# Two-layer masked graph-attention transformer with layer norms and an MLP

A Trainium2 kernel in Tile, and a series of changes to it. Each change is traced through the code, then its result is given.

The `plain` path runs a software pipeline: each call of `period` advances up to five consecutive graphs, so layer 0 of one graph, its MLP, layer 1 of the graph before it and the loads of later graphs interleave in one written order. Scores are exponentiated on ScalarE without subtracting a maximum, multiplied by 0/1 masks on VectorE, and reduced on TensorE into weighted values (`product`) and row sums (`sums`), whose reciprocals `divide` applies. Tiles come from tagged pools with fixed buffer counts in SBUF, PSUM and DRAM, and dependencies tracked on each tile order the engines and DMA queues. Row sums and their reciprocals also accumulate in `total`; if its reduction is not below `LIMIT`, the `general` path recomputes every graph with a maximum-subtracted softmax.

## The inputs

The reference program's inputs, by name, type and shape:

~~~text
x: float32 [32, 512, 256]
adj: int32 [32, 512, 512]
L0_gnn_Wqkv: float32 [768, 256]
L0_gnn_bqkv: float32 [768]
L0_gnn_Wo: float32 [256, 256]
L0_gnn_bo: float32 [256]
L0_gnn_ln1_g: float32 [256]
L0_gnn_ln1_b: float32 [256]
L0_gnn_W1: float32 [1024, 256]
L0_gnn_b1: float32 [1024]
L0_gnn_W2: float32 [256, 1024]
L0_gnn_b2: float32 [256]
L0_gnn_ln2_g: float32 [256]
L0_gnn_ln2_b: float32 [256]
L1_gnn_Wq: float32 [256, 256]
L1_gnn_bq: float32 [256]
L1_gnn_Wk: float32 [256, 256]
L1_gnn_bk: float32 [256]
L1_gnn_Wv: float32 [256, 256]
L1_gnn_bv: float32 [256]
L1_gnn_Wo: float32 [256, 256]
L1_gnn_bo: float32 [256]
~~~

## The kernel

This version passes the check below.

~~~python
import math
from contextlib import ExitStack
import concourse.bass as bass
import concourse.tile as tile
from concourse import mybir
from concourse.masks import make_identity
from concourse._compat import with_exitstack
F32 = mybir.dt.float32
BF16 = mybir.dt.bfloat16
I32 = mybir.dt.int32
U16 = mybir.dt.uint16
AF = mybir.ActivationFunctionType
ALU = mybir.AluOpType
AX = mybir.AxisListType
PSUM = bass.MemoryType.PSUM
EPS = 1e-5
HEADS = 8
FAR = 2.0**120
LIMIT = 1e20
@with_exitstack
def kernel_body(ctx: ExitStack, tc: tile.TileContext, t: dict, out: bass.AP):
    nc = tc.nc
    x, adj = t["x"], t["adj"]
    B, N, D = x.shape
    P = 128
    NQ = N // P
    ND = D // P
    HD = D // HEADS
    HPC = P // HD
    DFF = t["L0_gnn_W1"].shape[1]
    NF = DFF // P
    SCALE = 1.0 / math.sqrt(HD)
    const = ctx.enter_context(tc.tile_pool(name="const", bufs=1))
    ctx.enter_context(nc.allow_non_contiguous_dma(reason="biases, once"))
    ident = const.tile([P, P], F32, name="ident")
    make_identity(nc, ident)
    ident_b = const.tile([P, P], BF16, name="ident_b")
    nc.vector.tensor_copy(ident_b, ident)
    neg_half = const.tile([P, NQ], F32, name="neg_half")
    nc.gpsimd.memset(neg_half, -0.5)
    ones = const.tile([P, HD], F32, name="ones")
    nc.gpsimd.memset(ones, 1.0)
    total = const.tile([P, N // HD], F32, name="total")
    nc.gpsimd.memset(total, 0.0)
    resident = []
    def weight(name):
        w = t[name]
        k, m = w.shape
        w_t = const.tile([P, k // P, m], F32, name=f"w_{name}")
        resident.append((w_t, w.rearrange("(c p) m -> p c m", p=P)))
        return w_t
    def spread(name, start=0, size=D):
        v = t[name]
        v_t = const.tile([P, size], F32, name=f"s_{name}")
        src = bass.AP(tensor=v.tensor, offset=v.offset + start, ap=[[0, P], [1, size]])
        resident.append((v_t, src))
        return v_t
    def column(name, start=0, size=D):
        v_t = const.tile([P, size // P], F32, name=f"c_{name}_{start}")
        resident.append((v_t, t[name][start : start + size].rearrange("(c p) -> p c", p=P)))
        return v_t
    wqkv = weight("L0_gnn_Wqkv")
    proj = [
        (
            [wqkv[:, :, i * D : (i + 1) * D] for i in range(3)],
            column("L0_gnn_bqkv", 0),
            column("L0_gnn_bqkv", D),
            column("L0_gnn_bqkv", 2 * D),
        )
    ]
    wo = [weight("L0_gnn_Wo")]
    bo = [spread("L0_gnn_bo")]
    w1, b1 = weight("L0_gnn_W1"), column("L0_gnn_b1", 0, DFF)
    w2, b2 = weight("L0_gnn_W2"), spread("L0_gnn_b2")
    g1, be1 = spread("L0_gnn_ln1_g"), spread("L0_gnn_ln1_b")
    g2, be2 = spread("L0_gnn_ln2_g"), spread("L0_gnn_ln2_b")
    proj.append(
        (
            [weight(f"L1_gnn_W{c}") for c in "qkv"],
            column("L1_gnn_bq"),
            column("L1_gnn_bk"),
            column("L1_gnn_bv"),
        )
    )
    wo.append(weight("L1_gnn_Wo"))
    bo.append(spread("L1_gnn_bo"))
    bov = [const.tile([P, D], F32, name=f"bov_{layer}") for layer in range(2)]
    def statistics(small, y, n):
        c = y.shape[1]
        mv = small.tile([P, c, 2], F32, tag="mv", name=f"mv_{n}")
        rs = small.tile([P, c], F32, tag="rs", name=f"rs_{n}")
        for i in range(c):
            st = small.tile([P, 6], F32, tag="st", name=f"st_{n}_{i}")
            nc.vector.bn_stats(st, y[:, i, :])
            nc.vector.bn_aggr(mv[:, i, :], st)
        nc.gpsimd.tensor_scalar(rs, mv[:, :, 1], EPS, None, ALU.add)
        nc.gpsimd.tensor_tensor(rs, rs, neg_half[:, :c], ALU.pow)
        return mv, rs
    def norm(small, dst, y, n):
        mv, rs = statistics(small, y, n)
        for i in range(y.shape[1]):
            nc.vector.tensor_scalar(
                dst[:, i, :], y[:, i, :], mv[:, i, 0:1], rs[:, i : i + 1], ALU.subtract, ALU.mult
            )
    def norm_affine(small, dst, y, g, b, n):
        mv, rs = statistics(small, y, n)
        for i in range(y.shape[1]):
            c = small.tile([P, D], F32, tag="cent", name=f"cent_{n}_{i}", bufs=2)
            nc.vector.scalar_tensor_tensor(c, y[:, i, :], mv[:, i, 0:1], g, ALU.subtract, ALU.mult)
            nc.vector.scalar_tensor_tensor(dst[:, i, :], c, rs[:, i : i + 1], b, ALU.mult, ALU.add)
    def plain(pools: ExitStack):
        work = pools.enter_context(tc.tile_pool(name="work", bufs=2))
        small = pools.enter_context(tc.tile_pool(name="small", bufs=4))
        ps_s = pools.enter_context(tc.tile_pool(name="ps_s", bufs=1, space=PSUM))
        ps_a = pools.enter_context(tc.tile_pool(name="ps_a", bufs=1, space=PSUM))
        ps_d = pools.enter_context(tc.tile_pool(name="ps_d", bufs=3, space=PSUM))
        hbm = pools.enter_context(tc.tile_pool(name="hbm", bufs=2, space=bass.MemoryType.DRAM))
        BEATS = ND * NQ
        def value_bias(layer):
            ps = ps_d.tile([P, D], F32, tag="d", name=f"psB_{layer}")
            bv = proj[layer][3]
            for k in range(ND):
                nc.tensor.matmul(
                    ps, bv[:, k : k + 1].to_broadcast([P, P]), wo[layer][:, k, :], start=(k == 0), stop=(k == ND - 1)
                )
            nc.vector.tensor_tensor(bov[layer], ps, bo[layer], ALU.add)
        def add_row(dst, row):
            nc.gpsimd.dma_start(out=dst, in_=row[:, None, :].to_broadcast([P, NQ, D]), accum_op=ALU.add)
        class Absent:
            def __getattr__(self, name):
                return lambda *args, **kw: None
        class Graph:
            def __init__(self, b):
                self.b = b
                self.mv, self.rs, self.pf, self.total = {}, {}, {}, {}
            def tile(self, tag, shape, dtype=F32, **kw):
                t = work.tile([P, *shape], dtype, tag=tag, name=f"{tag}_{self.b}", **kw)
                setattr(self, tag, t)
                return t
            def load(self):
                if not hasattr(self, "x"):
                    nc.sync.dma_start(out=self.tile("x", [NQ, D]), in_=x[self.b].rearrange("(c p) d -> p c d", p=P))
            def again(self):
                if not hasattr(self, "x1"):
                    nc.sync.dma_start(out=self.tile("x1", [NQ, D]), in_=x[self.b].rearrange("(c p) d -> p c d", p=P))
            def cast(self):
                if hasattr(self, "code"):
                    return
                self.code = hbm.tile([N, N], BF16, tag="code", name=f"code_{self.b}")
                nc.gpsimd.dma_start(
                    out=self.code.rearrange("(p c) k -> p (c k)", p=P),
                    in_=adj[self.b].rearrange("(p c) k -> p (c k)", p=P),
                )
            def entries(self):
                if hasattr(self, "m0"):
                    return
                nc.sync.dma_start(
                    out=self.tile("m0", [NQ, N], BF16), in_=self.code.rearrange("(c p) k -> p c k", p=P)
                )
                self.tile("m1", [NQ, N], BF16, bufs=3)
                for i in range(NQ):
                    nc.sync.dma_start_transpose(out=self.m1[:, i, :], in_=self.code[:, i * P : (i + 1) * P])
            def masks(self):
                nc.vector.tensor_tensor(self.m0, self.m0, self.m1, ALU.max)
                diagonal = self.m0.rearrange("p c (k q) -> p (c k) q", q=P)[:, :: NQ + 1, :]
                nc.vector.tensor_tensor(diagonal, diagonal, ident_b[:, None, :].to_broadcast([P, NQ, P]), ALU.max)
                nc.vector.tensor_scalar(self.m0, self.m0, 0.0, None, ALU.is_gt)
                nc.vector.tensor_scalar(self.m1, self.m1, 0.0, None, ALU.not_equal)
            def once(self):
                if self.b == 0:
                    value_bias(0)
            def once1(self):
                if self.b == 0:
                    value_bias(1)
            def residual(self):
                add_row(self.x1, bov[0])
                add_row(self.x, be2)
            def transpose(self, src, h):
                if h == 0:
                    self.tile("xT", [ND, N])
                ps = ps_d.tile([P, ND, 2 * P], F32, tag="d", name=f"psT_{self.b}_{h}")
                for c in range(ND):
                    for j in range(2):
                        nc.tensor.transpose(
                            ps[:, c, j * P : (j + 1) * P], src[:, 2 * h + j, c * P : (c + 1) * P], ident
                        )
                nc.scalar.copy(self.xT[:, :, h * 2 * P : (h + 1) * 2 * P], ps)
            def value(self, layer, h):
                if h == 0:
                    self.tile("v", [NQ, D])
                ps = ps_d.tile([P, 2, D], F32, tag="d", name=f"psV_{self.b}_{h}")
                for j in range(2):
                    at = slice((2 * h + j) * P, (2 * h + j + 1) * P)
                    for i in range(ND):
                        nc.tensor.matmul(
                            ps[:, j, :],
                            self.xT[:, i, at],
                            proj[layer][0][2][:, i, :],
                            start=(i == 0),
                            stop=(i == ND - 1),
                        )
                nc.scalar.copy(self.v[:, 2 * h : 2 * h + 2, :], ps)
            def query_key(self, layer, which, c, h=None):
                tag = ("qT", "kT")[which]
                dst = getattr(self, tag) if c or h else self.tile(tag, [ND, N])
                w, bias = proj[layer][0][which], proj[layer][1 + which]
                at = slice(0, N) if h is None else slice(h * 2 * P, (h + 1) * 2 * P)
                ps = ps_d.tile([P, at.stop - at.start], F32, tag="d", name=f"psQK_{self.b}_{which}_{c}_{h}")
                for i in range(ND):
                    nc.tensor.matmul(
                        ps, w[:, i, c * P : (c + 1) * P], self.xT[:, i, at], start=(i == 0), stop=(i == ND - 1)
                    )
                nc.scalar.activation(dst[:, c, at], ps, AF.Identity, bias=bias[:, c : c + 1])
            def scores(self, layer, k):
                if k == 0:
                    self.layer, self.p, self.acc = layer, {}, {}
                hg, kc = divmod(k, NQ)
                s = ps_s.tile([P, HPC, N], F32, tag="s", name=f"psS_{self.b}_{k}")
                for j in range(HPC):
                    at = slice(j * HD, (j + 1) * HD)
                    nc.tensor.matmul(
                        s[:, j, :], self.kT[at, hg, kc * P : (kc + 1) * P], self.qT[at, hg, :], start=True, stop=True
                    )
                p = work.tile([P, HPC, N], F32, tag="p", name=f"p_{self.b}_{k}", bufs=8)
                nc.scalar.activation(p, s, AF.Exp, scale=SCALE)
                self.p[k] = p
            def masked(self, layer, k):
                p, m = self.p[k], (self.m0, self.m1)[layer]
                nc.vector.tensor_tensor(p, p, m[:, k % NQ, None, :].to_broadcast([P, HPC, N]), ALU.mult)
            def product(self, k):
                hg, kc = divmod(k, NQ)
                if kc == 0:
                    self.acc[hg] = ps_a.tile([P, N], F32, tag="acc", name=f"psA_{self.b}_{hg}")
                for j in range(HPC):
                    h = hg * HPC + j
                    nc.tensor.matmul(
                        self.acc[hg][j * HD : (j + 1) * HD, :],
                        self.v[:, kc, h * HD : (h + 1) * HD],
                        self.p[k][:, j, :],
                        start=(kc == 0),
                        stop=(kc == NQ - 1),
                    )
                if kc == NQ - 1:
                    if hg == 0:
                        self.tile("cT", [ND, N], bufs=1)
                    nc.scalar.copy(self.cT[:, hg, :], self.acc[hg])
            def pair(self, k):
                if not self.final():
                    nc.gpsimd.dma_start(out=self.p[k], in_=self.p[k + 1], accum_op=ALU.add)
            def fold(self, dst, a, b):
                if not self.final():
                    nc.vector.tensor_tensor(self.p[dst], self.p[a], self.p[b], ALU.add)
            def final(self):
                return self.b == B - 1 and self.layer == 1
            def sums(self, k, hg, first=False, last=False):
                if first:
                    self.total[hg] = ps_d.tile([P, N], F32, tag="d", name=f"psR_{self.b}_{hg}")
                beats = [k]
                if self.final():
                    beats = range(hg * NQ, (hg + 1) * NQ) if last else []
                    first = True
                for i in beats:
                    for j in range(HPC):
                        nc.tensor.matmul(
                            self.total[hg][j * HD : (j + 1) * HD, :],
                            ones,
                            self.p[i][:, j, :],
                            start=first and i == beats[0],
                            stop=last and i == beats[-1],
                        )
            def divide(self, hg):
                sT = small.tile([P, N // HD, HD], F32, tag="sT", name=f"sT_{self.b}_{hg}", bufs=1)
                nc.vector.transpose(sT.rearrange("p a b -> p (a b)"), self.total[hg])
                r = small.tile([P, N // HD], F32, tag="r", name=f"r_{self.b}_{hg}")
                nc.vector.reciprocal(r, sT[:, :, 0])
                nc.gpsimd.tensor_tensor(total, total, sT[:, :, 0], ALU.add)
                nc.gpsimd.tensor_tensor(total, total, r, ALU.add)
                rT = small.tile([P, N], F32, tag="sT", name=f"rT_{self.b}_{hg}", bufs=1)
                nc.vector.transpose(rT, r[:, :, None].to_broadcast([P, N // HD, HD]))
                nc.vector.tensor_tensor(self.cT[:, hg, :], self.cT[:, hg, :], rT, ALU.mult)
            def statistics(self, y, n, i):
                if i == 0:
                    self.mv[n] = small.tile([P, NQ, 2], F32, tag=f"mv{n}", name=f"mv_{self.b}_{n}", bufs=2)
                    self.rs[n] = small.tile([P, NQ, 1], F32, tag=f"rs{n}", name=f"rs_{self.b}_{n}", bufs=2)
                st = small.tile([P, 6], F32, tag="st", name=f"st_{self.b}_{n}_{i}")
                nc.vector.bn_stats(st, y)
                nc.vector.bn_aggr(self.mv[n][:, i, :], st)
            def root(self, n, a, b):
                rs = self.rs[n][:, a:b, :]
                nc.gpsimd.tensor_scalar(rs, self.mv[n][:, a:b, 1:2], EPS, None, ALU.add)
                nc.gpsimd.tensor_tensor(rs, rs, neg_half[:, a:b, None], ALU.pow)
            def mean(self, n, i):
                return self.mv[n][:, i, 0:1]
            def affine(self, dst, y, g, b, n, i):
                c = small.tile([P, D], F32, tag="cent", name=f"cent_{self.b}_{n}_{i}", bufs=1)
                nc.vector.scalar_tensor_tensor(c, y, self.mean(n, i), g, ALU.subtract, ALU.mult)
                nc.vector.scalar_tensor_tensor(dst, c, self.rs[n][:, i, :], b, ALU.mult, ALU.add)
            def residual_statistics(self, psum, r, n, i):
                y = small.tile([P, D], F32, tag="y", name=f"y_{self.b}_{n}_{i}", bufs=4)
                nc.vector.tensor_tensor(y, psum, r[:, i, :], ALU.add)
                self.y[i] = y
                self.statistics(y, n, i)
            def project(self, layer, h):
                if h == 0:
                    self.y, self.po = {}, {}
                ps = ps_d.tile([P, 2, D], F32, tag="d", name=f"psO_{self.b}_{layer}_{h}")
                for j in range(2):
                    at = slice((2 * h + j) * P, (2 * h + j + 1) * P)
                    for k in range(ND):
                        nc.tensor.matmul(
                            ps[:, j, :], self.cT[:, k, at], wo[layer][:, k, :], start=(k == 0), stop=(k == ND - 1)
                        )
                self.po[h] = ps
            def out0(self, i):
                self.residual_statistics(self.po[i // 2][:, i % 2, :], self.x1, 1, i)
            def norm1(self, i):
                self.affine(self.x1[:, i, :], self.y.pop(i), g1, be1, 1, i)
            def hidden(self, h, f):
                if f == 0:
                    self.hT = getattr(self, "hT", {})
                    self.hT[h] = work.tile([P, NF, 2 * P], F32, tag="hT", name=f"hT_{self.b}_{h}", bufs=1)
                ps = ps_d.tile([P, 2, 2 * P], F32, tag="d", name=f"psH_{self.b}_{h}_{f}")
                for j in range(2):
                    at = slice((f + j) * P, (f + j + 1) * P)
                    for c in range(ND):
                        nc.tensor.matmul(
                            ps[:, j, :],
                            w1[:, c, at],
                            self.xT[:, c, h * 2 * P : (h + 1) * 2 * P],
                            start=(c == 0),
                            stop=(c == ND - 1),
                        )
                for j in range(2):
                    nc.scalar.activation(self.hT[h][:, f + j, :], ps[:, j, :], AF.Relu, bias=b1[:, f + j : f + j + 1])
            def residual1(self):
                add_row(self.x1, b2)
                self.tile("x2", [NQ, D])
            def residual2(self):
                add_row(self.x2, bov[1])
            def mlp(self, i):
                h, j = divmod(i, 2)
                ps = ps_d.tile([P, D], F32, tag="d", name=f"psF_{self.b}_{i}")
                for f in range(NF):
                    nc.tensor.matmul(
                        ps, self.hT[h][:, f, j * P : (j + 1) * P], w2[:, f, :], start=(f == 0), stop=(f == NF - 1)
                    )
                self.pf[i] = ps
            def out2(self, i):
                self.residual_statistics(self.pf[i], self.x1, 2, i)
            def norm2(self, i):
                z = small.tile([P, D], F32, tag="z", name=f"z_{self.b}_{i}", bufs=2)
                self.affine(z, self.y.pop(i), g2, self.x[:, i, :], 2, i)
                self.y[i] = z
                self.statistics(z, 3, i)
            def norm3(self, i):
                mean, rs = self.mean(3, i), self.rs[3][:, i, :]
                nc.vector.tensor_scalar(self.x2[:, i, :], self.y.pop(i), mean, rs, ALU.subtract, ALU.mult)
            def out1(self, i):
                self.residual_statistics(self.po[i // 2][:, i % 2, :], self.x2, 4, i)
            def offset(self, a, b):
                if a == 0:
                    self.ms = small.tile([P, NQ, 1], F32, tag="ms", name=f"ms_{self.b}", bufs=2)
                nc.vector.scalar_tensor_tensor(
                    self.ms[:, a:b, :], self.mv[4][:, a:b, 0:1], -1.0, self.rs[4][:, a:b, :], ALU.mult, ALU.mult
                )
            def norm4(self, i):
                nc.scalar.activation(
                    self.x2[:, i, :], self.y.pop(i), AF.Identity, bias=self.ms[:, i, :], scale=self.rs[4][:, i, :]
                )
            def store(self):
                nc.sync.dma_start(out=out[self.b].rearrange("(c p) d -> p c d", p=P), in_=self.x2)
        graphs = [Absent()] * 3 + [Graph(b) for b in range(B)] + [Absent()] * 4
        def period(a, b, c, d, e):
            a.product(7)
            c.scores(0, 0)
            a.fold(3, 6, 7)
            c.masked(0, 0)
            b.hidden(1, 0)
            b.hidden(1, 4)
            c.scores(0, 2)
            a.fold(3, 3, 4)
            b.hidden(1, 2)
            c.product(0)
            a.sums(3, 1, first=True, last=True)
            a.divide(1)
            c.masked(0, 2)
            c.scores(0, 4)
            b.hidden(1, 6)
            a.project(1, 0)
            a.out1(0)
            a.out1(1)
            c.scores(0, 1)
            a.project(1, 1)
            a.root(4, 0, 2)
            a.out1(2)
            a.out1(3)
            c.masked(0, 4)
            a.offset(0, 2)
            b.mlp(3)
            c.masked(0, 1)
            a.norm4(1)
            a.norm4(0)
            c.scores(0, 3)
            b.transpose(b.x2, 0)
            c.once()
            b.out2(3)
            b.mlp(2)
            c.scores(0, 5)
            c.product(1)
            c.product(2)
            c.residual()
            a.root(4, 2, 4)
            c.pair(0)
            b.root(2, 3, 4)
            c.masked(0, 3)
            b.out2(2)
            c.product(3)
            b.root(2, 2, 3)
            c.scores(0, 6)
            c.pair(2)
            b.norm2(3)
            b.query_key(1, 0, 0, 0)
            b.norm2(2)
            b.root(3, 3, 4)
            b.root(3, 2, 3)
            c.product(4)
            b.norm3(3)
            c.masked(0, 5)
            b.norm3(2)
            c.masked(0, 6)
            c.scores(0, 7)
            c.masked(0, 7)
            c.fold(2, 2, 0)
            c.fold(3, 6, 7)
            a.offset(2, 4)
            b.transpose(b.x2, 1)
            b.query_key(1, 1, 0, 0)
            b.value(1, 0)
            b.query_key(1, 0, 0, 1)
            c.pair(4)
            b.query_key(1, 1, 0, 1)
            b.scores(1, 0)
            c.product(5)
            c.fold(3, 3, 4)
            a.norm4(3)
            a.norm4(2)
            c.product(6)
            c.product(7)
            c.sums(2, 0, first=True, last=True)
            b.scores(1, 2)
            b.query_key(1, 0, 1)
            c.sums(3, 1, first=True, last=True)
            c.divide(0)
            c.divide(1)
            c.once1()
            b.scores(1, 1)
            b.query_key(1, 1, 1)
            b.residual2()
            c.project(0, 0)
            b.scores(1, 5)
            b.masked(1, 0)
            c.project(0, 1)
            c.out0(0)
            c.out0(1)
            b.masked(1, 1)
            c.root(1, 0, 2)
            b.value(1, 1)
            c.norm1(0)
            c.norm1(1)
            c.out0(3)
            c.out0(2)
            b.masked(1, 2)
            b.scores(1, 3)
            b.product(0)
            d.entries()
            a.store()
            b.product(1)
            c.transpose(c.x1, 0)
            b.pair(0)
            c.root(1, 2, 4)
            b.scores(1, 7)
            c.hidden(0, 0)
            c.hidden(0, 6)
            b.masked(1, 3)
            c.norm1(3)
            c.norm1(2)
            b.scores(1, 4)
            b.product(2)
            b.masked(1, 5)
            d.load()
            b.product(3)
            d.transpose(d.x, 0)
            d.again()
            b.pair(2)
            c.transpose(c.x1, 1)
            c.hidden(0, 4)
            d.transpose(d.x, 1)
            e.cast()
            c.residual1()
            d.value(0, 0)
            c.hidden(0, 2)
            d.value(0, 1)
            b.scores(1, 6)
            d.query_key(0, 1, 0)
            c.mlp(0)
            c.mlp(1)
            b.masked(1, 7)
            b.masked(1, 4)
            b.fold(2, 2, 0)
            b.masked(1, 6)
            d.masks()
            c.out2(0)
            c.out2(1)
            c.root(2, 0, 2)
            c.norm2(0)
            c.norm2(1)
            d.query_key(0, 1, 1)
            d.query_key(0, 0, 0)
            d.query_key(0, 0, 1)
            b.sums(2, 0, first=True, last=True)
            b.product(4)
            b.pair(4)
            b.product(5)
            b.divide(0)
            c.root(3, 0, 2)
            c.norm3(0)
            c.norm3(1)
            b.product(6)
        with tc.manual_schedule():
            first, second = graphs[3:5]
            first.load()
            for dst, src in resident[:4]:
                nc.sync.dma_start(out=dst, in_=src)
            first.cast()
            second.cast()
            first.entries()
            first.again()
            for dst, src in resident[4:6]:
                nc.sync.dma_start(out=dst, in_=src)
            second.load()
            second.again()
            second.entries()
            for dst, src in resident[6:]:
                nc.sync.dma_start(out=dst, in_=src)
            for k in range(-1, B + 2):
                period(*graphs[k + 1 : k + 6])
    with ExitStack() as pools:
        plain(pools)
    def general(pools: ExitStack):
        work = pools.enter_context(tc.tile_pool(name="g_work", bufs=1))
        small = pools.enter_context(tc.tile_pool(name="g_small", bufs=2))
        ps_s = pools.enter_context(tc.tile_pool(name="g_ps_s", bufs=1, space=PSUM))
        ps_t = pools.enter_context(tc.tile_pool(name="g_ps_t", bufs=2, space=PSUM))
        ps_a = pools.enter_context(tc.tile_pool(name="g_ps_a", bufs=1, space=PSUM))
        def plus_row(src, row, n):
            r = work.tile([P, NQ, D], F32, tag="xb", name=f"g_xb_{n}")
            nc.gpsimd.tensor_tensor(r, src, row[:, None, :].to_broadcast([P, NQ, D]), ALU.add)
            return r
        def transposed(src, n):
            r = work.tile([P, ND, N], F32, tag="xT", name=f"g_xT_{n}")
            for c in range(ND):
                ps = ps_t.tile([P, N], F32, tag="t", name=f"g_psT_{n}_{c}")
                for k in range(NQ):
                    nc.tensor.transpose(ps[:, k * P : (k + 1) * P], src[:, k, c * P : (c + 1) * P], ident)
                nc.scalar.copy(r[:, c, :], ps)
            return r
        def masks(a_t):
            m1 = work.tile([P, NQ, N], BF16, tag="m1", name="g_m1")
            nc.vector.tensor_scalar(m1, a_t, 0.0, -FAR, ALU.is_equal, ALU.mult)
            edge = work.tile([P, NQ, N], BF16, tag="edge", name="g_edge")
            nc.vector.tensor_scalar(edge, a_t, 0.0, None, ALU.is_gt)
            m0 = work.tile([P, NQ, N], BF16, tag="m0", name="g_m0")
            for i in range(NQ):
                ps = ps_t.tile([P, N], F32, tag="t", name=f"g_psM_{i}")
                here = slice(i * P, (i + 1) * P)
                nc.tensor.matmul(ps, ident_b, edge[:, i, :], start=True, stop=False)
                for k in range(NQ):
                    nc.tensor.matmul(ps[:, k * P : (k + 1) * P], edge[:, k, here], ident_b, start=False, stop=False)
                nc.tensor.matmul(ps[:, here], ident_b, ident_b, start=False, stop=True)
                nc.vector.tensor_scalar(m0[:, i, :], ps, 0.0, -FAR, ALU.is_equal, ALU.mult)
            return m0, m1
        def attention(xT, layer, mask, after):
            (wq, wk, wv), bq, bk, _ = proj[layer]
            n = f"g{layer}"
            qT = work.tile([P, ND, N], F32, tag="qT", name=f"qT_{n}")
            kT = work.tile([P, ND, N], F32, tag="kT", name=f"kT_{n}")
            v = work.tile([P, NQ, D], F32, tag="v", name=f"v_{n}")
            for c in range(ND):
                for dst, w, bias, scale in ((qT, wq, bq, SCALE), (kT, wk, bk, 1.0)):
                    ps = ps_t.tile([P, N], F32, tag="t", name=f"psQK_{n}_{c}")
                    for i in range(ND):
                        nc.tensor.matmul(
                            ps, w[:, i, c * P : (c + 1) * P], xT[:, i, :], start=(i == 0), stop=(i == ND - 1)
                        )
                    nc.vector.tensor_scalar(dst[:, c, :], ps, bias[:, c : c + 1], scale, ALU.add, ALU.mult)
            for c in range(NQ):
                ps = ps_t.tile([P, N], F32, tag="t", name=f"psV_{n}_{c}")
                for i in range(ND):
                    nc.tensor.matmul(
                        ps[:, :D], xT[:, i, c * P : (c + 1) * P], wv[:, i, :], start=(i == 0), stop=(i == ND - 1)
                    )
                nc.scalar.copy(v[:, c, :], ps[:, :D])
            for i in range(NQ):
                acc = ps_a.tile([P, D], F32, tag="a", name=f"psA_{n}_{i}")
                top = small.tile([P, HEADS], F32, tag="top", name=f"top_{n}_{i}")
                total = small.tile([P, HEADS], F32, tag="sum", name=f"sum_{n}_{i}")
                for h in range(HEADS):
                    at = slice((h % HPC) * HD, (h % HPC + 1) * HD)
                    s = ps_s.tile([P, N], F32, tag="s", name=f"psS_{n}_{i}_{h}")
                    nc.tensor.matmul(s, ident_b, mask[:, i, :], start=True, stop=False)
                    nc.tensor.matmul(
                        s, qT[at, h // HPC, i * P : (i + 1) * P], kT[at, h // HPC, :], start=False, stop=True
                    )
                    nc.vector.tensor_reduce(top[:, h : h + 1], s, AX.X, ALU.max, negate=True)
                    p = work.tile([P, N], F32, tag="p", name=f"p_{n}_{i}_{h}")
                    nc.scalar.activation(p, s, AF.Exp, bias=top[:, h : h + 1], accum_out=total[:, h : h + 1])
                    ps = ps_t.tile([P, N], F32, tag="t", name=f"psP_{n}_{i}_{h}")
                    for k in range(NQ):
                        nc.tensor.transpose(ps[:, k * P : (k + 1) * P], p[:, k * P : (k + 1) * P], ident)
                    pT = work.tile([P, N], F32, tag="pT", name=f"pT_{n}_{i}_{h}")
                    nc.scalar.copy(pT, ps)
                    for k in range(NQ):
                        nc.tensor.matmul(
                            acc[:, h * HD : (h + 1) * HD],
                            pT[:, k * P : (k + 1) * P],
                            v[:, k, h * HD : (h + 1) * HD],
                            start=(k == 0),
                            stop=(k == NQ - 1),
                        )
                rec = small.tile([P, HEADS], F32, tag="rec", name=f"rec_{n}_{i}")
                nc.vector.reciprocal(rec, total)
                c = small.tile([P, HEADS, HD], F32, tag="ctx", name=f"ctx_{n}_{i}")
                nc.vector.tensor_tensor(
                    c,
                    acc.rearrange("p (h d) -> p h d", d=HD),
                    rec[:, :, None].to_broadcast([P, HEADS, HD]),
                    ALU.mult,
                )
                cf = c.rearrange("p h d -> p (h d)")
                ps = ps_t.tile([P, N], F32, tag="t", name=f"psC_{n}_{i}")
                for k in range(ND):
                    nc.tensor.transpose(ps[:, k * P : (k + 1) * P], cf[:, k * P : (k + 1) * P], ident)
                cT = small.tile([P, D], F32, tag="ctxT", name=f"ctxT_{n}_{i}")
                nc.scalar.copy(cT, ps[:, :D])
                ps = ps_t.tile([P, N], F32, tag="t", name=f"psO_{n}_{i}")
                for k in range(ND):
                    nc.tensor.matmul(
                        ps[:, :D], cT[:, k * P : (k + 1) * P], wo[layer][:, k, :], start=(k == 0), stop=(k == ND - 1)
                    )
                after(i, ps[:, :D], top)
        with tc.For_i(0, B, 1) as b:
            a_t = work.tile([P, NQ, N], I32, tag="adj", name="g_adj")
            x_t = work.tile([P, NQ, D], F32, tag="x", name="g_x")
            nc.sync.dma_start(out=x_t, in_=x[bass.ds(b, 1)].rearrange("o (c p) d -> p (o c) d", p=P))
            nc.sync.dma_start(out=a_t, in_=adj[bass.ds(b, 1)].rearrange("o (c p) k -> p (o c) k", p=P))
            m0, m1 = masks(a_t)
            xb = plus_row(x_t, bov[0], "0")
            x1 = work.tile([P, NQ, D], F32, tag="x1", name="g_x1")
            def first_norm(i, y, top):
                r = small.tile([P, 1, D], F32, tag="y", name=f"g_y_{i}")
                nc.vector.tensor_tensor(r[:, 0, :], y, xb[:, i, :], ALU.add)
                norm_affine(small, x1[:, i : i + 1, :], r, g1, be1, f"g_1_{i}")
            attention(transposed(x_t, "0"), 0, m0, first_norm)
            x1T = transposed(x1, "1")
            x1b = plus_row(x1, b2, "1")
            hT = work.tile([P, NF, N], F32, tag="hT", name="g_hT")
            for f in range(NF):
                ps = ps_t.tile([P, N], F32, tag="t", name=f"g_psH_{f}")
                for c in range(ND):
                    nc.tensor.matmul(
                        ps, w1[:, c, f * P : (f + 1) * P], x1T[:, c, :], start=(c == 0), stop=(c == ND - 1)
                    )
                nc.scalar.activation(hT[:, f, :], ps, AF.Relu, bias=b1[:, f : f + 1])
            x2 = work.tile([P, NQ, D], F32, tag="x2", name="g_x2")
            for i in range(NQ):
                ps = ps_t.tile([P, N], F32, tag="t", name=f"g_psF_{i}")
                for f in range(NF):
                    nc.tensor.matmul(
                        ps[:, :D], hT[:, f, i * P : (i + 1) * P], w2[:, f, :], start=(f == 0), stop=(f == NF - 1)
                    )
                r = small.tile([P, 1, D], F32, tag="y", name=f"g_yf_{i}")
                nc.vector.tensor_tensor(r[:, 0, :], ps[:, :D], x1b[:, i, :], ALU.add)
                z = small.tile([P, 1, D], F32, tag="z", name=f"g_z_{i}")
                norm_affine(small, z, r, g2, be2, f"g_2_{i}")
                nc.gpsimd.tensor_tensor(z[:, 0, :], z[:, 0, :], x_t[:, i, :], ALU.add)
                norm(small, x2[:, i : i + 1, :], z, f"g_3_{i}")
            x2b = plus_row(x2, bov[1], "2")
            o = work.tile([P, NQ, D], F32, tag="o", name="g_o")
            def last_norm(i, y, top):
                nan = small.tile([P, 1], F32, tag="nan", name=f"g_nan_{i}")
                nc.gpsimd.tensor_scalar(nan, top[:, 0:1], FAR / 2, 3e38, ALU.is_ge, ALU.mult)
                nc.gpsimd.tensor_scalar(nan, nan, 3e38, 0.0, ALU.mult, ALU.mult)
                r = small.tile([P, 1, D], F32, tag="y", name=f"g_yl_{i}")
                nc.vector.scalar_tensor_tensor(r[:, 0, :], y, nan, x2b[:, i, :], ALU.add, ALU.add)
                norm(small, o[:, i : i + 1, :], r, f"g_4_{i}")
            attention(transposed(x2, "2"), 1, m1, last_norm)
            nc.sync.dma_start(out=out[bass.ds(b, 1)].rearrange("o (c p) d -> p (o c) d", p=P), in_=o)
    held = const.tile([1, 1], I32, name="held")
    with ExitStack() as pools:
        ps_f = pools.enter_context(tc.tile_pool(name="ps_f", bufs=1, space=PSUM))
        row = const.tile([P, 1], F32, name="total_row")
        nc.vector.tensor_reduce(row, total, AX.X, ALU.add)
        ps = ps_f.tile([1, 1], F32, name="ps_total")
        nc.tensor.matmul(ps, row, ones[:, 0:1], start=True, stop=True)
        nc.vector.tensor_scalar(held, ps, LIMIT, None, ALU.is_lt)
    with tc.If(nc.values_load(held, min_val=0, max_val=1) < 1):
        with ExitStack() as pools:
            general(pools)
_WEIGHTS = ["L0_gnn_Wqkv", "L0_gnn_Wo", "L0_gnn_W1", "L0_gnn_W2", "L1_gnn_Wq", "L1_gnn_Wk", "L1_gnn_Wv", "L1_gnn_Wo"]
_INS = [
    "x", "adj", "L0_gnn_bqkv", "L0_gnn_bo", "L0_gnn_ln1_g", "L0_gnn_ln1_b", "L0_gnn_b1", "L0_gnn_b2",
    "L0_gnn_ln2_g", "L0_gnn_ln2_b", "L1_gnn_bq", "L1_gnn_bk", "L1_gnn_bv", "L1_gnn_bo",
]
def kernel(**inputs):
    import numpy as _np
    import concourse.bacc as _bacc
    import concourse.tile as _tile
    from concourse import mybir as _mybir
    from concourse.bass_utils import run_bass_kernel_spmd as _run
    nc = _bacc.Bacc("TRN2", target_bir_lowering=False, num_devices=1)
    arrays, args = {}, {}
    for name in _INS + _WEIGHTS:
        a = _np.asarray(inputs[name])
        a = _np.ascontiguousarray(a.T if name in _WEIGHTS else a)
        arrays[f"in_{name}_dram"] = a
        args[name] = nc.dram_tensor(f"in_{name}_dram", a.shape, _mybir.dt.from_np(a.dtype), kind="ExternalInput").ap()
    out = nc.dram_tensor("out_0_dram", arrays["in_x_dram"].shape, _mybir.dt.float32, kind="ExternalOutput").ap()
    with _tile.TileContext(nc) as tc:
        kernel_body(tc, args, out)
    r = _run(nc, [arrays], core_ids=[0])
    return r.results[0]["out_0_dram"]
~~~

## The check

Each version is built for the chip and then run in the instruction-level simulator with its race detector on. The run must end, and the outputs must be finite and agree with the reference within bounds. A version can fail by a data race (a PSUM bank conflict among them), a semaphore race, a deadlock, NaN or inf, wrong values, a read of memory that it has not written, or a refusal by the build. The simulator fills memory that was never written with NaN and refuses most reads of bytes that still belong to an earlier tile. Tile gives a tile its slot at its first write; tiles of one tag take their slots in the order in which the code first writes them, while other ready work may be reordered; a deadlock over slots is found when the kernel is built.

## Change 1, to the kernel above

~~~diff
--- before.py
+++ after.py
@@ -132,7 +132,7 @@
         class Graph:
             def __init__(self, b):
                 self.b = b
-                self.mv, self.rs, self.pf, self.total = {}, {}, {}, {}
+                self.mv, self.rs, self.pf = {}, {}, {}
             def tile(self, tag, shape, dtype=F32, **kw):
                 t = work.tile([P, *shape], dtype, tag=tag, name=f"{tag}_{self.b}", **kw)
                 setattr(self, tag, t)
@@ -175,6 +175,43 @@
             def residual(self):
                 add_row(self.x1, bov[0])
                 add_row(self.x, be2)
+            def flip(self, n, i):
+                if i == 0:
+                    self.tile("v", [NQ, D])
+                    self.tile("kT", [ND, N])
+                if n > 0:
+                    h, j = divmod(i, 2)
+                    dst, src = self.flipped(n, h)[:, :, j * P : (j + 1) * P], getattr(self, f"x{n}")[:, i, :]
+                    nc.sync.dma_start_transpose(out=dst, in_=src.bitcast(U16))
+                elif self.b > 0:
+                    src = x[self.b, i * 2 * P : (i + 1) * 2 * P, :]
+                    nc.sync.dma_start_transpose(out=self.flipped(0, i), in_=src.bitcast(U16))
+            def flipped(self, n, h):
+                t = self.x2[:, :2, :] if n == 1 else self.v[:, 2 * h : 2 * h + 2, :]
+                return t.rearrange("p c d -> p (c d)").bitcast(U16).rearrange("p (a q) -> p a q", q=2 * P)
+            def sorted(self, n, h):
+                t = self.x2[:, 2:, :].rearrange("p c d -> p (c d)") if n == 1 else self.kT[:, h, :]
+                return t.bitcast(U16).rearrange("p (a q) -> p a q", q=2 * P)
+            def sort(self, n, h):
+                if n == 0 and self.b == 0:
+                    return
+                src, dst = self.flipped(n, h), self.sorted(n, h)
+                for w in range(2):
+                    for i in range(2):
+                        nc.sync.dma_start(
+                            out=dst[i * P // 2 : (i + 1) * P // 2, w * ND : (w + 1) * ND, :], in_=src[w::2, i::2, :]
+                        )
+            def join(self, n, h):
+                if n == 0 and self.b == 0:
+                    self.transpose(self.x, h)
+                    return
+                if h == 0:
+                    self.tile("xT", [ND, N])
+                words = self.xT.bitcast(U16).rearrange("p c (q w) -> p c q w", w=2)
+                for w in range(2):
+                    nc.scalar.copy(
+                        words[:, :, h * 2 * P : (h + 1) * 2 * P, w], self.sorted(n, h)[:, w * ND : (w + 1) * ND, :]
+                    )
             def transpose(self, src, h):
                 if h == 0:
                     self.tile("xT", [ND, N])
@@ -186,7 +223,7 @@
                         )
                 nc.scalar.copy(self.xT[:, :, h * 2 * P : (h + 1) * 2 * P], ps)
             def value(self, layer, h):
-                if h == 0:
+                if h == 0 and layer != 0:
                     self.tile("v", [NQ, D])
                 ps = ps_d.tile([P, 2, D], F32, tag="d", name=f"psV_{self.b}_{h}")
                 for j in range(2):
@@ -202,7 +239,7 @@
                 nc.scalar.copy(self.v[:, 2 * h : 2 * h + 2, :], ps)
             def query_key(self, layer, which, c, h=None):
                 tag = ("qT", "kT")[which]
-                dst = getattr(self, tag) if c or h else self.tile(tag, [ND, N])
+                dst = getattr(self, tag) if c or h or (which and layer == 0) else self.tile(tag, [ND, N])
                 w, bias = proj[layer][0][which], proj[layer][1 + which]
                 at = slice(0, N) if h is None else slice(h * 2 * P, (h + 1) * 2 * P)
                 ps = ps_d.tile([P, at.stop - at.start], F32, tag="d", name=f"psQK_{self.b}_{which}_{c}_{h}")
@@ -250,11 +287,14 @@
             def fold(self, dst, a, b):
                 if not self.final():
                     nc.vector.tensor_tensor(self.p[dst], self.p[a], self.p[b], ALU.add)
+            def add(self, dst, a):
+                if not self.final():
+                    nc.gpsimd.dma_start(out=self.p[dst], in_=self.p[a], accum_op=ALU.add)
             def final(self):
                 return self.b == B - 1 and self.layer == 1
             def sums(self, k, hg, first=False, last=False):
                 if first:
-                    self.total[hg] = ps_d.tile([P, N], F32, tag="d", name=f"psR_{self.b}_{hg}")
+                    self.total = ps_d.tile([P, N], F32, tag="d", name=f"psR_{self.b}_{hg}")
                 beats = [k]
                 if self.final():
                     beats = range(hg * NQ, (hg + 1) * NQ) if last else []
@@ -262,7 +302,7 @@
                 for i in beats:
                     for j in range(HPC):
                         nc.tensor.matmul(
-                            self.total[hg][j * HD : (j + 1) * HD, :],
+                            self.total[j * HD : (j + 1) * HD, :],
                             ones,
                             self.p[i][:, j, :],
                             start=first and i == beats[0],
@@ -270,7 +310,7 @@
                         )
             def divide(self, hg):
                 sT = small.tile([P, N // HD, HD], F32, tag="sT", name=f"sT_{self.b}_{hg}", bufs=1)
-                nc.vector.transpose(sT.rearrange("p a b -> p (a b)"), self.total[hg])
+                nc.vector.transpose(sT.rearrange("p a b -> p (a b)"), self.total)
                 r = small.tile([P, N // HD], F32, tag="r", name=f"r_{self.b}_{hg}")
                 nc.vector.reciprocal(r, sT[:, :, 0])
                 nc.gpsimd.tensor_tensor(total, total, sT[:, :, 0], ALU.add)
@@ -473,7 +513,9 @@
             b.scores(1, 3)
             b.product(0)
             d.entries()
+            d.flip(0, 0)
             a.store()
+            d.sort(0, 0)
             b.product(1)
             c.transpose(c.x1, 0)
             b.pair(0)
@@ -488,13 +530,15 @@
             b.product(2)
             b.masked(1, 5)
             d.load()
+            d.flip(0, 1)
             b.product(3)
-            d.transpose(d.x, 0)
+            d.join(0, 0)
+            d.sort(0, 1)
             d.again()
             b.pair(2)
             c.transpose(c.x1, 1)
             c.hidden(0, 4)
-            d.transpose(d.x, 1)
+            d.join(0, 1)
             e.cast()
             c.residual1()
             d.value(0, 0)
~~~

The change transposes layer 0's input by DMA as 16-bit halves through `v` and `kT`, joins them into `xT`, drops the second allocation of both buffers in that layer, and makes `total` a single attribute. Two things are to be checked: whether `flip`, `sort` and `join` finish with `v` and `kT` before projections overwrite them, and whether each `divide(hg)` reads the tile that `sums` filled for that `hg`.

For every graph but graph 0, which keeps the transposes on TensorE, `d.flip(0, 0)` and `d.flip(0, 1)` fill the two halves of `v`. Each `sort(0, h)` of such a graph reads `self.v[:, 2 * h : 2 * h + 2, :]` and writes `self.kT[:, h, :]`, which `join(0, h)` copies into `xT`. `d.value(0, 0)` is written after `d.join(0, 1)`, and `d.query_key(0, 1, 0)` after `d.value(0, 1)`. In layer 0 both keep the same tiles, so their writes are ordered behind the staging reads by the dependencies on `v` and `kT`. This place holds.

For `c`, `c.sums(2, 0, first=True, last=True)` binds `self.total` to a tile with the row sums of heads 0 to 3. `c.sums(3, 1, first=True, last=True)` then rebinds it to a tile for heads 4 to 7. Only after both come `c.divide(0)` and `c.divide(1)`, and each transposes `self.total`, the second tile.

`c.divide(0)` therefore multiplies `self.cT[:, 0, :]`, the contexts of heads 0 to 3, by the reciprocals for heads 4 to 7. All accesses are ordered, so the run ends, but in layer 0 of every graph heads 0 to 3 are normalised by the wrong sums and the output is wrong.

Verdict: it gives wrong values.

Result: the version gave wrong values.

~~~text
output 0 (32, 512, 256): relative error 3.833e-02 (under 2e-2 is asked for); farthest at (7, 290, 86): 2.0305001735687256 for 0.5979470610618591
~~~

## Change 2, to the kernel above

~~~diff
--- before.py
+++ after.py
@@ -132,7 +132,7 @@
         class Graph:
             def __init__(self, b):
                 self.b = b
-                self.mv, self.rs, self.pf, self.total = {}, {}, {}, {}
+                self.mv, self.rs, self.pf = {}, {}, {}
             def tile(self, tag, shape, dtype=F32, **kw):
                 t = work.tile([P, *shape], dtype, tag=tag, name=f"{tag}_{self.b}", **kw)
                 setattr(self, tag, t)
@@ -175,6 +175,43 @@
             def residual(self):
                 add_row(self.x1, bov[0])
                 add_row(self.x, be2)
+            def flip(self, n, i):
+                if i == 0:
+                    self.tile("v", [NQ, D])
+                    self.tile("kT", [ND, N])
+                if n > 0:
+                    h, j = divmod(i, 2)
+                    dst, src = self.flipped(n, h)[:, :, j * P : (j + 1) * P], getattr(self, f"x{n}")[:, i, :]
+                    nc.sync.dma_start_transpose(out=dst, in_=src.bitcast(U16))
+                elif self.b > 0:
+                    src = x[self.b, i * 2 * P : (i + 1) * 2 * P, :]
+                    nc.sync.dma_start_transpose(out=self.flipped(0, i), in_=src.bitcast(U16))
+            def flipped(self, n, h):
+                t = self.x2[:, :2, :] if n == 1 else self.v[:, 2 * h : 2 * h + 2, :]
+                return t.rearrange("p c d -> p (c d)").bitcast(U16).rearrange("p (a q) -> p a q", q=2 * P)
+            def sorted(self, n, h):
+                t = self.x2[:, 2:, :].rearrange("p c d -> p (c d)") if n == 1 else self.kT[:, h, :]
+                return t.bitcast(U16).rearrange("p (a q) -> p a q", q=2 * P)
+            def sort(self, n, h):
+                if n == 0 and self.b == 0:
+                    return
+                src, dst = self.flipped(n, h), self.sorted(n, h)
+                for w in range(2):
+                    for i in range(2):
+                        nc.sync.dma_start(
+                            out=dst[i * P // 2 : (i + 1) * P // 2, w * ND : (w + 1) * ND, :], in_=src[w::2, i::2, :]
+                        )
+            def join(self, n, h):
+                if n == 0 and self.b == 0:
+                    self.transpose(self.x, h)
+                    return
+                if h == 0:
+                    self.tile("xT", [ND, N])
+                words = self.xT.bitcast(U16).rearrange("p c (q w) -> p c q w", w=2)
+                for w in range(2):
+                    nc.scalar.copy(
+                        words[:, :, h * 2 * P : (h + 1) * 2 * P, w], self.sorted(n, h)[:, w * ND : (w + 1) * ND, :]
+                    )
             def transpose(self, src, h):
                 if h == 0:
                     self.tile("xT", [ND, N])
@@ -202,7 +239,7 @@
                 nc.scalar.copy(self.v[:, 2 * h : 2 * h + 2, :], ps)
             def query_key(self, layer, which, c, h=None):
                 tag = ("qT", "kT")[which]
-                dst = getattr(self, tag) if c or h else self.tile(tag, [ND, N])
+                dst = getattr(self, tag) if c or h or (which and layer == 0) else self.tile(tag, [ND, N])
                 w, bias = proj[layer][0][which], proj[layer][1 + which]
                 at = slice(0, N) if h is None else slice(h * 2 * P, (h + 1) * 2 * P)
                 ps = ps_d.tile([P, at.stop - at.start], F32, tag="d", name=f"psQK_{self.b}_{which}_{c}_{h}")
@@ -250,11 +287,14 @@
             def fold(self, dst, a, b):
                 if not self.final():
                     nc.vector.tensor_tensor(self.p[dst], self.p[a], self.p[b], ALU.add)
+            def add(self, dst, a):
+                if not self.final():
+                    nc.gpsimd.dma_start(out=self.p[dst], in_=self.p[a], accum_op=ALU.add)
             def final(self):
                 return self.b == B - 1 and self.layer == 1
             def sums(self, k, hg, first=False, last=False):
                 if first:
-                    self.total[hg] = ps_d.tile([P, N], F32, tag="d", name=f"psR_{self.b}_{hg}")
+                    self.total = ps_d.tile([P, N], F32, tag="d", name=f"psR_{self.b}_{hg}")
                 beats = [k]
                 if self.final():
                     beats = range(hg * NQ, (hg + 1) * NQ) if last else []
@@ -262,7 +302,7 @@
                 for i in beats:
                     for j in range(HPC):
                         nc.tensor.matmul(
-                            self.total[hg][j * HD : (j + 1) * HD, :],
+                            self.total[j * HD : (j + 1) * HD, :],
                             ones,
                             self.p[i][:, j, :],
                             start=first and i == beats[0],
@@ -270,7 +310,7 @@
                         )
             def divide(self, hg):
                 sT = small.tile([P, N // HD, HD], F32, tag="sT", name=f"sT_{self.b}_{hg}", bufs=1)
-                nc.vector.transpose(sT.rearrange("p a b -> p (a b)"), self.total[hg])
+                nc.vector.transpose(sT.rearrange("p a b -> p (a b)"), self.total)
                 r = small.tile([P, N // HD], F32, tag="r", name=f"r_{self.b}_{hg}")
                 nc.vector.reciprocal(r, sT[:, :, 0])
                 nc.gpsimd.tensor_tensor(total, total, sT[:, :, 0], ALU.add)
@@ -473,7 +513,9 @@
             b.scores(1, 3)
             b.product(0)
             d.entries()
+            d.flip(0, 0)
             a.store()
+            d.sort(0, 0)
             b.product(1)
             c.transpose(c.x1, 0)
             b.pair(0)
@@ -488,13 +530,15 @@
             b.product(2)
             b.masked(1, 5)
             d.load()
+            d.flip(0, 1)
             b.product(3)
-            d.transpose(d.x, 0)
+            d.join(0, 0)
+            d.sort(0, 1)
             d.again()
             b.pair(2)
             c.transpose(c.x1, 1)
             c.hidden(0, 4)
-            d.transpose(d.x, 1)
+            d.join(0, 1)
             e.cast()
             c.residual1()
             d.value(0, 0)
~~~

The change routes layer 0's input through DMA transposes staged in `v` and `kT`, leaves `value` allocating `v` again, and keeps one `total` tile per graph. Two things are to be checked: whether `self.total` at each `divide(hg)` is the tile summed for that `hg`, and whether the `v` allocated in `flip` has had its last access when `value` needs a slot for the next.

`self.total` now holds one tile. In layer 0 the calls stand as `c.sums(2, 0, first=True, last=True)`, `c.sums(3, 1, first=True, last=True)`, `c.divide(0)`, `c.divide(1)`. The first call fills a tile with the sums of heads 0 to 3; the second rebinds the attribute to a tile with those of heads 4 to 7. Both `divide` calls then transpose that second tile, so `c.divide(0)` scales heads 0 to 3 in `self.cT[:, 0, :]` by the reciprocals of heads 4 to 7. This place breaks, without any hazard. In layer 1, `b.divide(0)` follows `b.sums(2, 0, first=True, last=True)` with no other `sums` of that graph between.

Tag `v` has two slots. From `b.value(1, 0)` one belongs to layer 1 of `b`. The other is free after `c.product(7)`, so `d.flip(0, 0)` takes it. That tile's last access is `d.sort(0, 1)`, written before `d.value(0, 0)`, which reuses the slot. For graph 0, `flip` writes nothing and takes no slot.

The slots work out; layer 0's wrong normalisation reaches the output as wrong values.

Verdict: it gives wrong values.

Result: the version gave wrong values.

~~~text
output 0 (32, 512, 256): relative error 3.833e-02 (under 2e-2 is asked for); farthest at (7, 290, 86): 2.0305001735687256 for 0.5979472994804382
~~~

## Change 3, to the kernel above

~~~diff
--- before.py
+++ after.py
@@ -157,7 +157,7 @@
                 nc.sync.dma_start(
                     out=self.tile("m0", [NQ, N], BF16), in_=self.code.rearrange("(c p) k -> p c k", p=P)
                 )
-                self.tile("m1", [NQ, N], BF16, bufs=3)
+                self.tile("m1", [NQ, N], BF16, bufs=4)
                 for i in range(NQ):
                     nc.sync.dma_start_transpose(out=self.m1[:, i, :], in_=self.code[:, i * P : (i + 1) * P])
             def masks(self):
@@ -169,6 +169,7 @@
             def once(self):
                 if self.b == 0:
                     value_bias(0)
+                    graphs[3].masks()
             def once1(self):
                 if self.b == 0:
                     value_bias(1)
~~~

The change gives `m1` four buffers instead of three and makes `once` call `masks` on `graphs[3]` when the first graph reaches it. Two things are to be checked: whether the work pool with the larger `m1` fits in SBUF beside the other pools, and whether `m0` and `m1` of that graph hold the right masks for every `masked` call on either side of the added call.

The calls in `period` fix `NQ` = 4, `ND` = 2 and `NF` = 8. Per partition, `work` holds nine tags of 8,192 bytes (`x`, `x1`, `m0`, `xT`, `v`, `qT`, `kT`, `x2`, `hT`), 65,536 for `p`, 4,096 for `cT`, and with `bufs=4` 16,384 for `m1`: 159,744. `const` holds 32,768 of weights, 9,216 of `D`-wide rows and 1,280 of small tiles: 43,264. `small` needs 10,176: `sT` 2,048, `y` 4,096, `z` 2,048, `cent` 1,024, the rest 960, each tile rounded up to 32 bytes.

These add up to 213,184 bytes. The Trainium skill's SBUF page leaves 224 − 16 = 208 KiB, or 212,992. `small` opens after `const` and `work`, and comes up short; the fourth `m1` buffer alone is 4,096 bytes.

The added `masks` call meets 0/1 tiles. For entries of zero or more, `m1` is nonzero only where `m0` is, so the repeat changes nothing. A negative entry gives `m1` a 1 that the repeat's `ALU.max` copies into `m0`, a second fault where `m0` held 0. It needs a run, and the build already refuses at pool `small`.

Verdict: the build refuses it.

Result: the version was refused by the build.

~~~text
ValueError: Not enough space for pool "small" with 9.9375 kb per partition, max_allocated=0 in MemoryType.SB. There was 9.59375 kb per partition left
  Pool allocated at kernel.py:113
  line 730, in kernel: kernel_body(tc, args, out)
~~~

## Change 4, to the kernel above

~~~diff
--- before.py
+++ after.py
@@ -138,22 +138,16 @@
                 setattr(self, tag, t)
                 return t
             def load(self):
-                if not hasattr(self, "x"):
-                    nc.sync.dma_start(out=self.tile("x", [NQ, D]), in_=x[self.b].rearrange("(c p) d -> p c d", p=P))
+                nc.sync.dma_start(out=self.tile("x", [NQ, D]), in_=x[self.b].rearrange("(c p) d -> p c d", p=P))
             def again(self):
-                if not hasattr(self, "x1"):
-                    nc.sync.dma_start(out=self.tile("x1", [NQ, D]), in_=x[self.b].rearrange("(c p) d -> p c d", p=P))
+                nc.sync.dma_start(out=self.tile("x1", [NQ, D]), in_=x[self.b].rearrange("(c p) d -> p c d", p=P))
             def cast(self):
-                if hasattr(self, "code"):
-                    return
                 self.code = hbm.tile([N, N], BF16, tag="code", name=f"code_{self.b}")
                 nc.gpsimd.dma_start(
                     out=self.code.rearrange("(p c) k -> p (c k)", p=P),
                     in_=adj[self.b].rearrange("(p c) k -> p (c k)", p=P),
                 )
             def entries(self):
-                if hasattr(self, "m0"):
-                    return
                 nc.sync.dma_start(
                     out=self.tile("m0", [NQ, N], BF16), in_=self.code.rearrange("(c p) k -> p c k", p=P)
                 )
~~~

The change removes the guards from `load`, `again`, `cast` and `entries`, so the calls in `period` repeat for the first two graphs what the prologue issued, except `first.cast()`. Two things are to be checked: whether each replaced tile of `x`, `x1`, `m0` and `m1` can give up its slot when a later one needs it, and whether every reader uses a copy that is fully written.

The prologue's `x` tiles for graphs 0 and 1 fill both slots of their tag, and the same holds for `x1` and `m0`. Each has one access, its load, because `d.load()`, `d.again()` and `d.entries()` rebind the attributes before `d.transpose(d.x, 0)`, `d.masks()` and the next period's `c.residual()` read them. A slot is thus free once that load lands. `m1` has three slots: the repeat for graph 0 can take the third, and the one for graph 1 a prologue tile's, whose only accesses are four transposes. `code` is a DRAM tile. `d.entries()` in the first period reads graph 0's `code` again, and `e.cast()` stands after it; graph 1's old `code` was last read by `second.entries()`. Each replaced tile of `x`, `x1`, `m0` and `m1` can give up its slot.

Each repeat writes its whole tile: one DMA for `x`, `x1`, `m0` and `code`, and transposes for all four `i` of `m1`. In the second period `d.entries()` reads the `code` that the previous `e.cast()` wrote, ordered by the dependency on that DRAM tile. Readers after a rebinding use the new, fully written copy, with the same data as the old one.

Verdict: it passes the check.

Result: the version passed the check.
